# A change to a kernel

A Trainium2 kernel in raw Bass. Each change is traced through the code before it is run; then its result is given, and at the end why.

## The inputs

From the reference program:

~~~python
kernel_name = 'mk_conv_attn_hybrid_d2_conv_nhwc512_r4_12e8d4'
~~~

The reference program's inputs, by name, type and shape:

~~~text
x: float32 [8, 16, 16, 128]
L0_conv_Wf: float32 [128, 16]
L0_conv_bf: float32 [16]
L0_conv_Wg: float32 [128, 16]
L0_conv_bg: float32 [16]
L0_conv_Wh: float32 [128, 16]
L0_conv_bh: float32 [16]
L0_conv_Wv: float32 [16, 128]
L0_conv_bv: float32 [128]
L0_conv_gamma: float32 []
L1_attn_v: float32 [128, 1]
L1_attn_W1: float32 [128, 128]
L1_attn_W2: float32 [128, 128]
L1_attn_W3: float32 [128, 128]
L1_ffn_Wr: float32 [8, 128]
L1_ffn_br: float32 [8]
L1_ffn_W1: float32 [8, 128, 256]
L1_ffn_b1: float32 [8, 256]
L1_ffn_W2: float32 [8, 256, 128]
L1_ffn_b2: float32 [8, 128]
~~~

## The kernel

This version passes the check below. Parts that the changes do not touch are left out, as marked.

~~~python
from contextlib import ExitStack
import numpy as np
import concourse.bass as bass
from concourse import mybir
F32 = mybir.dt.float32
BF16 = mybir.dt.bfloat16
F16 = mybir.dt.float16
I32 = mybir.dt.int32
U32 = mybir.dt.uint32
ALU = mybir.AluOpType
ACT = mybir.ActivationFunctionType
AX_X = mybir.AxisListType.X
P = 128
B = 8
S = 256
D = 128
DH = 16
WIN = 5
OLD = WIN - 1
HALF = S // P
TS = 16
TILES = S // TS
E = 8
HID = 256
# ... lines 25 to 36 stand in the diff
NODE_H = (np.log(22.0) - np.log(1e-8)) / (NODES - 1)
def node_constants():
    a = np.exp(np.log(1e-8) + NODE_H * np.arange(NODES)).astype(np.float32)
    h = np.float32(NODE_H)
    return a, h, float(np.sum(float(h) * np.tanh(a.astype(np.float64))))
def shape_constants():
    a, h, _ = node_constants()
    c = np.zeros((P, 2 * P + 1 + E + W4), np.float32)
    c[:, 0:P] = np.eye(P)
    c[0:NODES, P:2 * P] = h * np.float32(WS)
    c[NODES, P:2 * P] = 1.0
    c[0:NODES, 2 * P] = a / 2
    c[:, 2 * P + 1:2 * P + 1 + E] = np.arange(E)
    for j in range(OLD):
        c[:, 2 * P + 1 + E + j * B:2 * P + 1 + E + (j + 1) * B] = -np.log(OLD - j) * WS
    return c
def build(nc, x, Wf, bf, Wg, bg, Wh, bh, Wv, bv, gamma, v, W1, W2, W3, Wr, br, F1, b1, F2, b2, consts, out):
    K0 = node_constants()[2]
    x_tok_dram = x.rearrange("b h w c -> b (h w) c").rearrange("b (u p) c -> p (b u) c", p=P)
    out_dram = out.rearrange("b h w c -> b (h w) c")
    with ExitStack() as ctx:
        def sb(name, shape, dt=F32):
            return ctx.enter_context(nc.sbuf_tensor(name, shape, dt))
        def pair(name, shape, dt=F32):
            return [sb(f"{name}{i}", shape, dt) for i in range(2)]
        def sem(name):
            return ctx.enter_context(nc.semaphore(name))
        bank = [ctx.enter_context(nc.psum_tensor(f"bank{i}", [P, 512], F32)) for i in range(8)]
        cst = sb("cst", [P, 2 * P + 1 + E + W4])
        ident = cst[:, 0:P]
        fold_w = cst[:, P:2 * P]
        half_nodes = cst[0:NODES, 2 * P:2 * P + 1]
        iota8 = cst[:, 2 * P + 1:2 * P + 1 + E]
        g_init = cst[:, 2 * P + 1 + E:]
# ... lines 71 to 76 left out
        def parts(name, n):
            return [sb(f"{name}_{i}", [P, n], F16) for i in range(2)]
        w2p, w3p, w13p, vp, nvp, wrp = (parts(n, P if n != "wrp" else E) for n in ("w2p", "w3p", "w13p", "vp", "nvp", "wrp"))
        f1p = parts("f1p", E * HID)
        f1s = sb("f1s", [P, E * HID])
# ... lines 82 to 88 left out
        wr_rows = sb("wr_rows", [E, D])
        wrT = sb("wrT", [P, E])
        brb = sb("brb", [P, E])
        f1 = sb("f1", [P, E, HID])
        f2 = sb("f2", [P, UNITS, D])
        b1_rows = sb("b1_rows", [UNITS, P])
        b1T = sb("b1T", [P, UNITS])
        b2s = sb("b2s", [E, D])
# ... lines 97 to 102 left out
        nmax = pair("nmax", [P, HALF])
        esum = pair("esum", [P, HALF])
        rsum = pair("rsum", [P, HALF])
        prob = pair("prob", [P, HALF, S])
        probT = pair("probT", [P, HALF, S])
        ctxT = pair("ctxT", [DH, S])
        t1T = sb("t1T", [P, S, B])
        bst = pair("bst", [P, HALF, 6])
        bmv = pair("bmv", [P, HALF, 2])
        bve = pair("bve", [P, HALF])
        brs = pair("brs", [P, HALF])
        bnm = pair("bnm", [P, HALF])
        hn = pair("hn", [P, HALF, D])
        hT = sb("hT", [P, S + WIN, B])
        hp = [sb(f"hp{i}", [P, S + WIN, B], F16) for i in range(2)]
        hst = pair("hst", [P, STG])
        hpst = [pair(f"hpst{i}_", [P, STG], F16) for i in range(2)]
        Tf = pair("Tf", [P, W5])
        Tp = [pair(f"Tp{i}_", [P, W5], F16) for i in range(2)]
        th = pair("th", [P, W5, 2])
        GF = pair("GF", [P, W4])
# ... lines 124 to 130 stand in the diff
        acc = pair("acc", [P, D])
        mst = sb("mst", [P, 6])
        mmv = sb("mmv", [P, 2])
        mve = sb("mve", [P, 1])
        mrs = sb("mrs", [P, 1])
        xn = sb("xn", [P, D])
        xnT = [pair(f"xnT{i}_", [P, P], F16) for i in range(2)]
        lg = sb("lg", [P, E])
        top = sb("top", [P, 8])
        topi = sb("topi", [P, 8], U32)
        topf = sb("topf", [P, 8])
        mask0 = sb("mask0", [P, E])
        mask = sb("mask", [P, E])
        dl = sb("dl", [P, E])
        ul = sb("ul", [P, E])
        rl = sb("rl", [P, E])
# ... lines 147 to 152 stand in the diff
        hid = pair("hid", [P, P])
        psA = bank[0:2]
        psS = bank[2:4]
# ... lines 156 to 161 stand in the diff
        pads, init = sem("pads"), sem("init")
        xt_ps, xt_sb, xt_sb_act, fg_ps, f_sb, g_sb, hh_ps, hh_sb = (
            sem(n) for n in ("xt_ps", "xt_sb", "xt_sb_act", "fg_ps", "f_sb", "g_sb", "hh_ps", "hh_sb"))
        wt_ps, wt_sb = sem("wt_ps"), sem("wt_sb")
        sc_ps, mx_done, exp_done, rs_done, pn_done = (sem(n) for n in ("sc_ps", "mx_done", "exp_done", "rs_done", "pn_done"))
        pt_ps, pt_sb, cx_ps, cx_sb, o_ps, t1_done = (sem(n) for n in ("pt_ps", "pt_sb", "cx_ps", "cx_sb", "o_ps", "t1_done"))
        tk_ps, bst_done, bmv_done, bve_done, brs_done, bnm_done = (
            sem(n) for n in ("tk_ps", "bst_done", "bmv_done", "bve_done", "brs_done", "bnm_done"))
        hn_done, ht_ps, ht_done = sem("hn_done"), sem("ht_ps"), sem("ht_done")
        hst_loaded = sem("hst_loaded")
        hpst_loaded = [sem(f"hpst_loaded{i}") for i in range(2)]
        h1_done, h2_done = sem("h1_done"), sem("h2_done")
        split, fsplit = sem("split"), sem("fsplit")
        projected = sem("projected")
        t1_ready = sem("t1_ready")
        tf_ready = sem("tf_ready")
        t2_ready = sem("t2_ready")
        score_ready = sem("score_ready")
        th_ready = sem("th_ready")
        crit_ready = sem("crit_ready")
        z_ready = sem("z_ready")
        r1_ready = sem("r1_ready")
        r2_ready = sem("r2_ready")
        g_ready = sem("g_ready")
        f_ready = sem("f_ready")
        y_ready = sem("y_ready")
        yh_ready = sem("yh_ready")
        c_ready = sem("c_ready")
        d_ready = sem("d_ready")
        e_ready = sem("e_ready")
        t2_done, tok_ps, copied, stats, aggr, ve_done, rstd_done, xn_done, xn_ps, xnT_done, xnT2_done, lg_ps = (
            sem(n) for n in ("t2_done", "tok_ps", "copied", "stats", "aggr", "ve_done", "rstd_done", "xn_done",
                             "xn_ps", "xnT_done", "xnT2_done", "lg_ps"))
        lg_done, top_done, topi_done, topf_done, m0_done, mask_done, dl_done, ul_done, rl_done, r2_done, el_done = (
            sem(n) for n in ("lg_done", "top_done", "topi_done", "topf_done", "m0_done", "mask_done", "dl_done",
# ... lines 197 to 202 stand in the diff
        SPLITS = 4 * 2 + 2 + 2
        block = ctx.enter_context(nc.Block())
        def bc(ap, n=WIN):
            return ap.unsqueeze(1).to_broadcast([P, n, B])
        def in5(ap):
            return ap.rearrange("p (w b) -> p w b", b=B)
        def over_tiles(eng, tile):
            for k in range(2):
                tile(k, TS * k, TS, True)
            with eng.Fori(0, (TILES - 2) // 2) as p:
                base = p * (2 * TS)
                tile(2, base + 2 * TS, TS, True)
                tile(3, base + 3 * TS, TS, True)
            tile(TILES, TS * TILES, TS, False)
            tile(TILES + 1, TS * (TILES + 1), ACC_LAG, False)
        def experts_step(k, base, i, last):
            j, jb = k - 1, base - TS
            j2, jb2 = k - 2, base - 2 * TS
            has, has2 = j >= 0 and not last, j2 >= 0
            unit = expert = None
            if i >= LEAD and has:
                unit = (j % 2, jb, i - LEAD)
            if i < LEAD and has2:
                unit = (j2 % 2, jb2, i - LEAD + UNITS)
            if i >= ACC_LAG and (i - ACC_LAG) % 2 == 0 and has:
                expert = (j % 2, jb, (i - ACC_LAG) // 2)
            if i < ACC_LAG and (i - ACC_LAG) % 2 == 0 and has2 and (i + TS - ACC_LAG) // 2 < E:
                expert = (j2 % 2, jb2, (i + TS - ACC_LAG) // 2)
            return ((j % 2, jb) if has else None), unit, expert
        @block.sync
        def _(sp):
# ... lines 234 to 245 left out
            def load(m, base):
                for src, dst, done in staged:
                    flat = src[:, :, :].rearrange("p t b -> p (t b)")
                    sp.dma_start(dst[m % 2][:, :], flat[:, bass.ds(base * B, STG)]).then_inc(done, 16)
            def reload(m, base):
                sp.wait_ge(th_ready, base - TS + 1)
                load(m, base)
            def store(j, base):
                end = base + TS
                sp.wait_ge(acc_done, end)
                sp.wait_ge(b2_done, end)
                sp.dma_start(out_dram[:, bass.ds(base, TS), :], acc[j % 2][:, :]).then_inc(stored, 16)
# ... lines 258 to 261 left out
            for _, _, done in staged:
                sp.wait_ge(done, 16)
            load(3, 3 * TS)
            with sp.Fori(0, (TILES - 4) // 2) as p:
                base = p * (2 * TS)
                for j in range(2):
                    store(j, base + j * TS)
                    reload(j, base + (j + 4) * TS)
            for j in range(TILES - 4, TILES):
                store(j, j * TS)
            sp.wait_ge(stored, (TILES + 1) * TS)
        @block.gpsimd
        def _(pool):
            for t in [hT] + hp:
                pool.memset(t[:, S:S + WIN, :], 0.0).then_inc(pads, 1)
            pool.memset(neghalf[:, :], -0.5).then_inc(pads, 1)
            pool.dma_start(bhc[:, :], bh.rearrange("(p o) -> p o", o=1)).then_inc(ld_bias, 16)
            pool.dma_start(bvc[:, :], bv.rearrange("(p o) -> p o", o=1)).then_inc(ld_bias, 16)
            pool.dma_start(gam[:, :], gamma.partition_broadcast(DH)).then_inc(ld_bias, 16)
            pool.memset(acc[1][:, :], 0.0).then_inc(stored, TS)
            pool.wait_ge(pads, 4)
            for b in range(B):
                pool.wait_ge(bve_done, b + 1)
                pool.tensor_tensor(brs[b % 2][:, :], bve[b % 2][:, :], neghalf[:, :], ALU.pow).then_inc(brs_done, 1)
            pool.tensor_scalar(f1s[:, :], f1[:, :, :].rearrange("p e h -> p (e h)"), WS, None, ALU.mult).then_inc(fsplit, 1)
            pool.wait_ge(fsplit, 1)
            pool.tensor_copy(f1p[0][:, :], f1s[:, :]).then_inc(fsplit, 1)
            pool.wait_ge(fsplit, 2)
            pool.tensor_tensor(f1p[1][:, :], f1s[:, :], f1p[0][:, :], ALU.subtract).then_inc(fsplit, 1)
# ... lines 291 to 299 stand in the diff
            act.dma_start(wfg[:, 0:DH], Wf).then_inc(ld_attn, 16)
            act.dma_start(wfg[:, 32:32 + DH], Wg).then_inc(ld_attn, 16)
            act.dma_start(bfg[0:DH, :], bf.rearrange("(p o) -> p o", o=1)).then_inc(ld_attn, 16)
            act.dma_start(bfg[32:32 + DH, :], bg.rearrange("(p o) -> p o", o=1)).then_inc(ld_attn, 16)
            act.dma_start(wh[:, :], Wh).then_inc(ld_attn, 16)
            act.dma_start(wv[:, :], Wv).then_inc(ld_attn, 16)
            for g in (1, 3):
                act.wait_ge(xt_ps, g + 1)
                act.copy(xT[:, 2 * g:2 * g + 2, :].rearrange("p b s -> p (b s)"), bank[g][:, :]).then_inc(xt_sb_act, 1)
            def copy_g(c):
                act.wait_ge(ld_attn, 16 * 6)
                act.wait_ge(fg_ps, c + 1)
                act.activation(gT[:, 2 * c:2 * c + 2, :].rearrange("p b s -> p (b s)"), bank[6 + c % 2][32:32 + DH, :],
                               ACT.Identity, bias=bfg[32:32 + DH, 0:1]).then_inc(g_sb, 1)
            def copy_hh():
                act.wait_ge(hh_ps, 1)
                act.copy(hh[:, :, :].rearrange("p i d -> p (i d)"), bank[4][:, 0:B * HALF * DH]).then_inc(hh_sb, 1)
            def exp_rows(b):
# ... lines 318 to 320 left out
                for u in range(HALF):
                    act.activation(prob[b % 2][:, u, :], bank[b % 2][:, u * S:(u + 1) * S], ACT.Exp,
                                   bias=nmax[b % 2][:, u:u + 1], accum_out=esum[b % 2][:, u:u + 1]).then_inc(exp_done, 1)
            def copy_probT(b):
# ... lines 325 to 327 left out
                act.copy(probT[b % 2][:, :, :].rearrange("p j n -> p (j n)"), bank[2 + b % 2][:, :]).then_inc(pt_sb, 1)
            def normalise(b):
# ... lines 330 to 333 left out
                for u in range(HALF):
                    act.activation(hn[b % 2][:, u, :], bank[6][:, u * P:(u + 1) * P], ACT.Identity,
                                   bias=bnm[b % 2][:, u:u + 1], scale=brs[b % 2][:, u:u + 1]).then_inc(hn_done, 1)
            def copy_hT(b):
                act.wait_ge(ht_ps, b + 1)
                act.copy(hp[0][:, 0:S, b], bank[7][:, 0:S]).then_inc(h1_done, 1)
                act.copy(hT[:, 0:S, b], bank[7][:, 0:S]).then_inc(ht_done, 1)
            copy_g(0)
            for i in range(B + 4):
# ... lines 343 to 346 left out
                if i == B:
                    act.wait_ge(prep, 2)
                    act.activation(ul[:, :], vrep[:, 0:E], ACT.Gelu)
# ... lines 350 to 352 left out
                    copy_probT(i - 1)
                if 0 <= i - 4 < B:
                    copy_hT(i - 4)
                if 0 <= i - 3 < B:
                    normalise(i - 3)
            def tanh_of_item(p):
                act.activation(Tp[0][p][:, :], psA[p][:, 0:W5], ACT.Tanh, scale=1 / WS).then_inc(t1_ready, 1)
                act.activation(Tf[p][:, :], psA[p][:, 0:W5], ACT.Tanh, scale=1 / WS).then_inc(tf_ready, 1)
            act.wait_ge(projected, 1)
            tanh_of_item(1)
            act.wait_ge(z_ready, 1)
            act.activation(GF[1][0:NODES, :], Z[1][:, :], ACT.Tanh, bias=half_nodes, scale=half_nodes).then_inc(f_ready, 1)
            def tile(k, base, steps, chain):
                for i in range(steps):
                    first = k == 0 and i == 0
                    n = base + i
                    p = (i - 1) % 2
                    early, unit, _ = experts_step(k, base, i, k > TILES)
# ... lines 371 to 390 stand in the diff
                        if i == 8:
                            act.wait_ge(dl_done, jb + TS)
                            act.activation(ul[:, :], dl[:, :], ACT.Tanh, scale=0.5).then_inc(ul_done, TS)
                    if chain and not first:
# ... lines 395 to 400 stand in the diff
        @block.tensor
        def _(pe):
            pe.wait_ge(ld_cst, 16)
            for g in range(4):
                pe.wait_ge(ld_x[g], 16)
                for c in range(4):
                    mm = pe.transpose(bank[g][:, c * P:(c + 1) * P], x_tok[:, 4 * g + c, :], ident)
                mm.then_inc(xt_ps, 1)
            def project_fg(c):
                pe.wait_ge((xt_sb, xt_sb_act)[c % 2], c // 2 + 1)
                if c == 0:
                    pe.wait_ge(ld_attn, 16 * 6)
                    pe.wait_ge(prep, 1)
                if c >= 2:
                    pe.wait_ge(f_sb, c - 1)
                    pe.wait_ge(g_sb, c - 1)
                pe.matmul(bank[6 + c % 2][0:48, :], wfg[:, :], xT[:, 2 * c:2 * c + 2, :].rearrange("p b s -> p (b s)"),
                          start=True, stop=True).then_inc(fg_ps, 1)
            def project_h():
# ... lines 420 to 426 left out
                pe.transpose(bank[5][:, 0:E], wr_rows[:, :], ident[0:E, 0:E])
# ... lines 428 to 463 left out
            def transpose_t1(b):
# ... lines 465 to 468 left out
                for u in range(HALF):
                    mm = pe.transpose(bank[6][:, u * P:(u + 1) * P], t1T[:, u * P:(u + 1) * P, b], ident)
# ... lines 471 to 482 left out
                    project_fg(i + 1)
                if i < B:
                    scores(i)
                if 0 <= i - 3 < B:
                    transpose_t1(i - 3)
                if 0 <= i - 2 < B:
                    context(i - 2)
                if 0 <= i - 4 < B:
                    transpose_h(i - 4)
                if i == 0:
                    project_h()
                if 0 <= i - 1 < B:
                    transpose_prob(i - 1)
                if 0 <= i - 2 < B:
                    project_out(i - 2)
            pe.wait_ge(pads, 3)
            pe.wait_ge(h1_done, B)
            pe.wait_ge(h2_done, B)
# ... lines 501 to 506 stand in the diff
                                   stop=(stop and n == len(which) - 1))
                return mm
            w2w, w3w, w13w, vw, nvw = ([t[:, :] for t in w] for w in (w2p, w3p, w13p, vp, nvp))
            def h_parts(k, i, steps):
                if k < 2:
                    return [hp[j][:, k * TS + i:k * TS + i + steps, :].rearrange("p t b -> p (t b)") for j in range(2)]
                return [hpst[j][k % 2][:, i * B:(i + steps) * B] for j in range(2)]
            product(psA[1][:, 0:W5], w2w, h_parts(0, 0, WIN), True, True).then_inc(projected, 1)
            def early_work(i, par, jb):
                if i == 0:
                    pe.wait_ge(t2_done, jb + TS)
                    pe.transpose(psT[:, 0:P], t2T[:, :, :].rearrange("p b t -> p (b t)"), ident).then_inc(tok_ps, TS)
                if i == 3:
                    pe.wait_ge(xn_done, jb + TS)
                    pe.transpose(psT[:, 0:P], xn[:, :], ident).then_inc(xn_ps, TS)
                if i == 5:
                    pe.wait_ge(xnT_done, jb + TS)
                    pe.wait_ge(xnT2_done, jb + TS)
                    for n, (i3, j2) in enumerate(PRODUCTS):
                        mm = pe.matmul(psT[:, 0:E], xnT[j2][par][:, :], wrp[i3][:, :], start=(n == 0),
                                       stop=(n == len(PRODUCTS) - 1))
                    mm.then_inc(lg_ps, TS)
                if i == 11:
                    pe.wait_ge(comb_done, jb + TS)
                    pe.transpose(psT[0:E, 0:P], comb[par][:, :], ident).then_inc(ct_ps, TS)
                if i == 13:
                    pe.wait_ge(ct_done, jb + TS)
                    pe.matmul(psT[:, 0:P], combT[:, :], b2s[:, :], start=True, stop=True).then_inc(b2_ps, TS)
            def tile(k, base, steps, chain):
                for i in range(steps):
                    first = k == 0 and i == 0
                    n = base + i
                    p = (i - 1) % 2
# ... lines 540 to 556 stand in the diff
                                pe.wait_ge(done, base - TS)
                        if first:
                            pe.wait_ge(tf_ready, 1)
# ... lines 560 to 574 stand in the diff
                            if k == 1 and u == 0:
# ... lines 576 to 586 stand in the diff
                                       start=(half == 0), stop=(half == HH - 1))
                        if half == HH - 1:
                            mm.then_inc(down_ps, 2)
                    if early:
                        early_work(i, *early)
            over_tiles(pe, tile)
        @block.vector
        def _(dve):
            def split2(whole, to, done):
                dve.tensor_scalar(to[0][:, :], whole, WS, None, ALU.mult).then_inc(split, 1)
                dve.wait_ge(split, done + 1)
                dve.scalar_tensor_tensor(to[1][:, :], whole, WS, to[0][:, :], ALU.mult, ALU.subtract).then_inc(split, 1)
                return done + 2
            dve.memset(wfg[:, DH:32], 0.0).then_inc(prep, 1)
            for g in (0, 2):
                dve.wait_ge(xt_ps, g + 1)
                dve.tensor_copy(xT[:, 2 * g:2 * g + 2, :].rearrange("p b s -> p (b s)"), bank[g][:, :]).then_inc(xt_sb, 1)
            dve.wait_ge(ld_w, 16 * 4)
            dve.tensor_copy(vrep[:, :], vcol[:, 0:1].to_broadcast([P, P])).then_inc(prep, 1)
            dve.tensor_tensor(w13[:, :], w1[:, :], w3[:, :], ALU.add).then_inc(prep, 1)
            def copy_f(c):
                dve.wait_ge(ld_attn, 16 * 6)
                dve.wait_ge(fg_ps, c + 1)
                dve.tensor_scalar(fT[:, 2 * c:2 * c + 2, :].rearrange("p b s -> p (b s)"), bank[6 + c % 2][0:DH, :],
                                  bfg[0:DH, 0:1], None, ALU.add).then_inc(f_sb, 1)
            copy_f(0)
            def split_weights():
# ... lines 614 to 618 left out
                for i in range(2):
                    dve.tensor_scalar(nvp[i][:, :], vp[i][:, :], -1.0, None, ALU.mult).then_inc(split, 1)
# ... lines 621 to 627 left out
            def normalise_prob(b):
                dve.wait_ge(exp_done, 2 * (b + 1))
                dve.reciprocal(rsum[b % 2][:, :], esum[b % 2][:, :]).then_inc(rs_done, 1)
                dve.wait_ge(rs_done, b + 1)
                for u in range(HALF):
                    ins = dve.tensor_scalar(prob[b % 2][:, u, :], prob[b % 2][:, u, :], rsum[b % 2][:, u:u + 1], None,
                                            ALU.mult)
                ins.then_inc(pn_done, 1)
            def context(b):
# ... lines 637 to 640 left out
                dve.tensor_scalar(ctxT[b % 2][:, :], bank[4][0:DH, 0:S], bhc[:, 0:1], gam[:, 0:1], ALU.add, ALU.mult
                                  ).then_inc(cx_sb, 1)
            def residual(b):
                dve.wait_ge(o_ps, b + 1)
                dve.scalar_tensor_tensor(t1T[:, :, b], bank[5][:, 0:S], bvc[:, 0:1], xT[:, b, :], ALU.add, ALU.add
                                         ).then_inc(t1_done, 1)
            def moments(b):
# ... lines 648 to 657 left out
                if b >= 2:
                    dve.wait_ge(brs_done, b - 1)
                dve.tensor_scalar(bve[b % 2][:, :], bmv[b % 2][:, :, 1], EPS, None, ALU.add).then_inc(bve_done, 1)
            def shift(b):
                dve.wait_ge(brs_done, b + 1)
                if b >= 2:
                    dve.wait_ge(hn_done, 2 * (b - 1))
                dve.scalar_tensor_tensor(bnm[b % 2][:, :], bmv[b % 2][:, :, 0], -1.0, brs[b % 2][:, :], ALU.mult,
                                         ALU.mult).then_inc(bnm_done, 1)
            def second_part_h(b):
                dve.wait_ge(ht_ps, b + 1)
                dve.wait_ge(h1_done, b + 1)
                dve.wait_ge(ht_done, b + 1)
                dve.tensor_tensor(hp[1][:, 0:S, b], bank[7][:, 0:S], hp[0][:, 0:S, b], ALU.subtract).then_inc(h2_done, 1)
            def initial_state():
                for q in range(2):
                    dve.memset(th[q][:, :, 0], 0.0).then_inc(init, 1)
                    dve.memset(th[q][:, W4:W5, 1], 1.0).then_inc(init, 1)
# ... lines 676 to 683 stand in the diff
                if i < B:
                    row_max(i)
                if 0 <= i - 3 < B:
                    moments(i - 3)
                if 0 <= i - 2 < B:
                    context(i - 2)
                if i < B:
                    normalise_prob(i)
                if 0 <= i - 3 < B:
                    shift(i - 3)
                if 0 <= i - 2 < B:
                    residual(i - 2)
                if 0 <= i - 4 < B:
                    second_part_h(i - 4)
                if i == 0:
                    done = split_weights()
                if i == 1:
                    dve.wait_ge(wt_ps, 1)
                    dve.tensor_copy(wrT[:, :], bank[5][:, 0:E]).then_inc(prep, 1)
                    dve.tensor_copy(b1T[:, :], bank[5][:, 64:64 + UNITS]).then_inc(wt_sb, 1)
                    dve.wait_ge(prep, 4)
                    split2(wrT[:, :], wrp, done)
                if i == B + 1:
                    initial_state()
            dve.wait_ge(init, 9)
            dve.tensor_copy(GF[1][NODES:P, :], g_init[NODES:P, :]).then_inc(g_ready, 1)
            dve.wait_ge(tf_ready, 1)
            dve.wait_ge(t1_ready, 1)
            dve.tensor_tensor(Tp[1][1][:, :], Tf[1][:, :], Tp[0][1][:, :], ALU.subtract).then_inc(t2_ready, 1)
            dve.wait_ge(ht_done, B)
            dve.tensor_copy(ybuf[0][:, 0, :], hT[:, 0, :]).then_inc(y_ready, 1)
            for side, ready in ((0, d_ready), (1, e_ready)):
                dve.tensor_scalar(DE[0][:, :, side].rearrange("p (w b) -> p w b", b=B), bc(hT[:, 0, :]), 0.5, None,
# ... lines 717 to 741 stand in the diff
                                      ).then_inc(xnT2_done, TS)
                if i == 6:
# ... lines 744 to 750 stand in the diff
                    dve.wait_ge(top_done, n)
                    dve.max_index(topi[:, :], top[:, :], lg[:, :]).then_inc(topi_done, TS)
                    dve.tensor_scalar(dl[:, :], lg[:, :], top[:, 0:1], None, ALU.subtract).then_inc(dl_done, TS)
# ... lines 754 to 792 stand in the diff
                                                CC[frm][:, B:W5 + B, 1].rearrange("p (w b) -> p w b", b=B), by,
                                                bc(yh[:, :]), ALU.mult, ALU.add)
            def add_expert(par, jb, e):
                dve.wait_ge(down_ps, jb + 2 * (e + 1))
                if e == 0:
                    dve.wait_ge(comb_done, jb + TS)
                    dve.wait_ge(copied, jb + TS)
                else:
                    dve.wait_ge(acc_done, jb + 2 * e)
                if e == (B2_STEP + 1 - ACC_LAG) // 2:
                    dve.wait_ge(b2_done, jb + TS)
                dve.scalar_tensor_tensor(acc[par][:, :], psO[e % 2][:, 0:D], comb[par][:, e:e + 1], acc[par][:, :],
                                         ALU.mult, ALU.add).then_inc(acc_done, 2)
            def tile(k, base, steps, chain):
                for i in range(steps):
                    n = base + i
                    p, q = (i - 1) % 2, i % 2
                    early, _, expert = experts_step(k, base, i, k > TILES)
                    if chain and not (k == 0 and i == 0):
                        dve.wait_ge(tf_ready, n + 1)
                        dve.tensor_tensor(Tp[1][p][:, :], Tf[p][:, :], Tp[0][p][:, :], ALU.subtract
                                          ).then_inc(t2_ready, 1)
                        if not (k == 0 and i == 1):
                            halves(p, q, 1, 0.5).then_inc(e_ready, 1)
                    def other():
                        if expert:
# ... lines 819 to 840 stand in the diff
                        h = hT[:, k * TS + i, :] if k < 2 else hst[k % 2][:, i * B:(i + 1) * B]
# ... lines 842 to 847 stand in the diff
                        dve.wait_ge(c_ready, n)
                        dve.wait_ge(yh_ready, n)
                        halves(q, p, 0, -0.5).then_inc(d_ready, 1)
            over_tiles(dve, tile)
_INS = ["x", "L0_conv_Wf", "L0_conv_bf", "L0_conv_Wg", "L0_conv_bg", "L0_conv_Wh", "L0_conv_bh", "L0_conv_Wv",
        "L0_conv_bv", "L0_conv_gamma", "L1_attn_v", "L1_attn_W1", "L1_attn_W2", "L1_attn_W3", "L1_ffn_Wr",
        "L1_ffn_br", "L1_ffn_W1", "L1_ffn_b1", "L1_ffn_W2", "L1_ffn_b2"]
def kernel(**inputs):
    import numpy as _np
    import concourse.bacc as _bacc
    from concourse import mybir as _mybir
    from concourse.bass_utils import run_bass_kernel_spmd as _run
    nc = _bacc.Bacc("TRN2", target_bir_lowering=False, num_devices=1)
    arrays, args = {}, []
    for name in _INS:
        a = _np.ascontiguousarray(inputs[name])
        arrays[f"in_{name}_dram"] = a
        args.append(nc.dram_tensor(f"in_{name}_dram", a.shape, _mybir.dt.from_np(a.dtype), kind="ExternalInput").ap())
# ... lines 866 to 872 left out
~~~

## The check

Each version is built for the chip and then run in the instruction-level simulator with its race detector on. The run must end, and the outputs must be finite and agree with the reference within bounds. A version can fail by a data race, a semaphore race, a deadlock, NaN or inf, wrong values, a read of memory that it has not written, or a refusal by the build. The simulator fills memory that was never written with NaN and refuses most reads of bytes that still belong to an earlier tile. The race detector takes semaphore waits and drains, with what follows from them, as order. Queue order serves between TensorE's matmuls and transposes, except in the row-tile case below; on another engine it does not order a compute instruction's write after an earlier compute instruction's read, whatever the distance. It also counts as data races, when nothing orders them, two engines on one PSUM bank and 32-partition quadrant, reads included; two matmuls from different row tiles of one tiling mode into one bank and quadrant; and two Pool instructions in which different Q7 cores both read or both write the same 16 partitions, the cores being counted from each operand's start partition. A wait on an engine's compute instruction covers its earlier compute instructions. Most reads of SBUF or PSUM bytes last written under another tensor's name are refused, padding included.

## Change 1, to the kernel above

~~~diff
--- before.py
+++ after.py
@@ -25,12 +25,12 @@
 HH = HID // P
 UNITS = E * HH
 LEAD = 7
-ACC_LAG = 12
+ACC_LAG = 11
 W5 = WIN * B
 W4 = OLD * B
 HCOLS = (S + WIN) * B
 STG = (TS + WIN) * B
-B2_STEP = 15
+B2_STEP = 14
 EPS = 1e-5
 WS = 64.0
 NODES = 64
@@ -124,7 +124,8 @@
         Z = pair("Z", [NODES, W4])
         DE = pair("DE", [P, W5, 2])
         CC = pair("CC", [P, W5 + B, 2])
-        Rp = [pair(f"Rp{i}_", [P, B], F16) for i in range(2)]
+        C16 = pair("C16", [P, B, 2], F16)
+        R2 = pair("R2", [P, B], F16)
         yh = sb("yh", [P, B])
         ybuf = pair("ybuf", [P, TS, B])
         t2T = sb("t2T", [P, B, TS])
@@ -147,6 +148,7 @@
         el = sb("el", [P, E])
         es = sb("es", [P, 1])
         ers = sb("ers", [P, 1])
+        rprob = sb("rprob", [P, E])
         r2 = sb("r2", [P, E])
         comb = pair("comb", [P, E])
         combT = sb("combT", [E, P])
@@ -156,6 +158,8 @@
         psH = bank[4]
         psO = bank[5:7]
         psT = bank[7]
+        def hidden(k, u):
+            return (psA if k >= TILES and u % 2 else [psH] * 2)[0][:, 0:P]
         ld_cst, ld_w, ld_attn, ld_bias, ld_ffn = (sem(n) for n in ("ld_cst", "ld_w", "ld_attn", "ld_bias", "ld_ffn"))
         ld_x = [sem(f"ld_x{g}") for g in range(4)]
         prep = sem("prep")
@@ -197,6 +201,7 @@
                              "ul_done", "rl_done", "r2_done", "el_done"))
         es_done, ers_done, comb_done, ct_ps, ct_done, b2_ps, b2_done = (
             sem(n) for n in ("es_done", "ers_done", "comb_done", "ct_ps", "ct_done", "b2_ps", "b2_done"))
+        prob_done = sem("prob_done")
         up_ps, gelu_done = sem("up_ps"), sem("gelu_done")
         down_ps, acc_done = sem("down_ps"), sem("acc_done")
         stored = sem("stored")
@@ -291,9 +296,22 @@
             def tile(k, base, steps, chain):
                 early, _, _ = experts_step(k, base, 0, k > TILES)
                 if early:
-                    jb = early[1]
+                    par, jb = early
+                    pool.wait_ge(y_ready, jb + TS)
+                    t1 = t1T[:, :, :].rearrange("p t b -> p (t b)")[:, bass.ds(jb * B, TS * B)]
+                    pool.tensor_tensor(t2T[:, :, :].rearrange("p b t -> p t b"), in5(t1), ybuf[par][:, :, :], ALU.add
+                                       ).then_inc(t2_done, TS)
                     pool.wait_ge(ve_done, jb + TS)
                     pool.tensor_tensor(mrs[:, :], mve[:, :], neghalf[:, 0:1], ALU.pow).then_inc(rstd_done, TS)
+                    pool.wait_ge(rstd_done, jb + TS)
+                    pool.wait_ge(copied, jb + TS)
+                    pool.tensor_scalar(xn[:, :], acc[par][:, :], mmv[:, 0:1], mrs[:, 0:1], ALU.subtract, ALU.mult
+                                       ).then_inc(xn_done, TS)
+                    pool.wait_ge(ers_done, jb + TS)
+                    pool.tensor_scalar(rprob[:, :], el[:, :], ers[:, 0:1], None, ALU.mult).then_inc(prob_done, TS)
+                    pool.wait_ge(mask_done, jb + TS)
+                    pool.wait_ge(prob_done, jb + TS)
+                    pool.tensor_tensor(comb[par][:, :], rprob[:, :], mask[:, :], ALU.mult).then_inc(comb_done, TS)
             over_tiles(pool, tile)
         @block.scalar
         def _(act):
@@ -371,20 +389,8 @@
                     if chain and not first:
                         act.wait_ge(projected, n + 1)
                         tanh_of_item(p)
-                    _, before, _ = (experts_step(k, base, i - 1, k > TILES) if i else
-                                    experts_step(k - 1, base - TS, TS - 1, k - 1 > TILES))
-                    if before:
-                        jp, jb, u = before
-                        act.wait_ge(up_ps, jb + u + 1)
-                        act.activation(hid[u % 2][:, :], psH[:, 0:P], ACT.Gelu, bias=b1T[:, u:u + 1], scale=1 / WS
-                                       ).then_inc(gelu_done, 1)
                     if early:
                         par, jb = early
-                        if i == 1:
-                            act.wait_ge(stats, jb + TS)
-                            if k >= 2:
-                                act.wait_ge(stored, jb)
-                            act.copy(acc[par][:, :], psT[:, 0:P]).then_inc(copied, TS)
                         if i == 4:
                             act.wait_ge(xn_ps, jb + TS)
                             act.copy(xnT[0][par][:, :], psT[:, 0:P]).then_inc(xnT_done, TS)
@@ -395,6 +401,20 @@
                         act.wait_ge(score_ready, n)
                         act.activation(th[p][:, 0:W4, 1], psS[p][:, 0:W4], ACT.Tanh, bias=-K0 / 2, scale=0.5 / WS
                                        ).then_inc(th_ready, 1)
+                    if early and i == 1:
+                        act.wait_ge(stats, jb + TS)
+                        if k >= 2:
+                            act.wait_ge(stored, jb)
+                        act.copy(acc[par][:, :], psT[:, 0:P]).then_inc(copied, TS)
+                    if early and i == 8:
+                        act.wait_ge(ul_done, jb + TS)
+                        act.activation(rl[:, :], ul[:, :], ACT.Identity, bias=1.0, scale=-1.0).then_inc(rl_done, TS)
+                    if unit:
+                        jp, jb, u = unit
+                        act.wait_ge(up_ps, jb + u + 1)
+                        act.activation(hid[u % 2][:, :], hidden(k, u), ACT.Gelu, bias=b1T[:, u:u + 1], scale=1 / WS
+                                       ).then_inc(gelu_done, 1)
+                    if chain and not first:
                         act.wait_ge(z_ready, n + 1)
                         act.activation(GF[p][0:NODES, :], Z[p][:, :], ACT.Tanh, bias=half_nodes, scale=half_nodes).then_inc(f_ready, 1)
             over_tiles(act, tile)
@@ -501,6 +521,7 @@
             pe.wait_ge(exp_done, 2 * B)
             pe.wait_ge(split, SPLITS)
             PRODUCTS = [(0, 0), (1, 0), (0, 1)]
+            ALL_PRODUCTS = PRODUCTS + [(1, 1)]
             def product(out, weight, data, start, stop, which=PRODUCTS):
                 for n, (i, j) in enumerate(which):
                     mm = pe.matmul(out, weight[i], data[j], start=(start and n == 0),
@@ -540,17 +561,14 @@
                     early, unit, _ = experts_step(k, base, i, k > TILES)
                     q = i % 2
                     if chain and not first:
-                        relu = [bc(Rp[j][p][:, :]) for j in range(2)]
+                        relu = [bc(C16[p][:, :, 1]), bc(R2[p][:, :])]
                         pe.wait_ge(r1_ready, n)
-                        product(in5(psA[p][:, 0:W5]), w3w, relu, False, False, PRODUCTS[:2])
+                        product(in5(psA[p][:, 0:W5]), w3w, relu, False, False, ALL_PRODUCTS[:2])
                         pe.wait_ge(r2_ready, n)
-                        product(in5(psA[p][:, 0:W5]), w3w, relu, False, True, PRODUCTS[2:]).then_inc(projected, 1)
-                        pe.wait_ge(f_ready, n)
-                        pe.wait_ge(g_ready, n)
-                        pe.matmul(psS[p][:, 0:W4], fold_w, GF[1 - p][:, :], start=False, stop=False)
-                        tanh4 = [Tp[j][p][:, 0:W4] for j in range(2)]
-                        pe.wait_ge(t1_ready, n + 1)
-                        product(psS[p][:, 0:W4], vw, tanh4, False, False, PRODUCTS[:2])
+                        product(in5(psA[p][:, 0:W5]), w3w, relu, False, True, ALL_PRODUCTS[2:]).then_inc(projected, 1)
+                        if k == 0 and i == 1:
+                            pe.wait_ge(t2_ready, 1)
+                        product(psS[p][:, 0:W4], nvw, [Tp[j][1 - p][:, B:W5] for j in range(2)], True, False)
                     if chain:
                         if i == 0 and k > 1:
                             for done in hpst_loaded:
@@ -560,15 +578,21 @@
                         product(psA[q][:, 0:W5], w2w, h_parts(k, i + 1, WIN), True, False)
                         product(in5(psA[q][:, 0:W5]), w13w, [bc(h) for h in h_parts(k, i, 1)],
                                 False, False)
+                    if chain and not first:
+                        pe.wait_ge(g_ready, n)
+                        pe.wait_ge(f_ready, n)
+                        pe.matmul(psS[p][:, 0:W4], fold_w, GF[1 - p][:, :], start=False, stop=False)
+                        tanh4 = [Tp[j][p][:, 0:W4] for j in range(2)]
+                        pe.wait_ge(t1_ready, n + 1)
+                        product(psS[p][:, 0:W4], vw, tanh4, False, False, PRODUCTS[:2])
                         pe.wait_ge(t2_ready, n + 1)
-                    if chain and not first:
                         product(psS[p][:, 0:W4], vw, tanh4, False, True, PRODUCTS[2:]).then_inc(score_ready, 1)
-                    if chain:
-                        product(psS[q][:, 0:W4], nvw, [Tp[j][1 - q][:, B:W5] for j in range(2)], True, False)
                     _, before, _ = (experts_step(k, base, i - 1, k > TILES) if i else
                                     experts_step(k - 1, base - TS, TS - 1, k - 1 > TILES))
-                    if before:
+                    if before and not (k >= TILES and unit):
                         pe.wait_ge(gelu_done, before[1] + before[2] + 1)
+                    elif before:
+                        pe.wait_ge(gelu_done, before[1] + before[2] + (1 if k == TILES and i == 0 else 0))
                     if unit:
                         jp, jb, u = unit
                         if not before:
@@ -576,11 +600,12 @@
                                 pe.wait_ge(fsplit, 3)
                             else:
                                 pe.wait_ge(gelu_done, jb + u)
-                        product(psH[:, 0:P], [f1p[m][:, u * P:(u + 1) * P] for m in range(2)],
+                        product(hidden(k, u), [f1p[m][:, u * P:(u + 1) * P] for m in range(2)],
                                 [xnT[m][jp][:, :] for m in range(2)], True, True).then_inc(up_ps, 1)
                     if before:
                         jp, jb, u = before
                         e, half = u // HH, u % HH
+                        pe.wait_ge(gelu_done, jb + u + 1)
                         if half == 0 and not (k == 1 and e < 2):
                             pe.wait_ge(acc_done, jb + 2 * (e - 2) + 2)
                         mm = pe.matmul(psO[e % 2][:, 0:D], hid[u % 2][:, :], f2[:, u, :],
@@ -676,8 +701,8 @@
                     dve.memset(CC[q][:, :, :], 0.0).then_inc(init, 1)
                     dve.memset(GF[q][NODES:P, :], 0.0).then_inc(init, 1)
                     dve.memset(Z[q][:, :], 1.0).then_inc(z_ready if q == 1 else init, 1)
-                dve.memset(Rp[0][0][:, :], 0.0).then_inc(r1_ready, 1)
-                dve.memset(Rp[1][0][:, :], 0.0).then_inc(r2_ready, 1)
+                dve.memset(C16[0][:, :, :], 0.0).then_inc(r1_ready, 1)
+                dve.memset(R2[0][:, :], 0.0).then_inc(r2_ready, 1)
             for i in range(B + 4):
                 if i < 3:
                     copy_f(i + 1)
@@ -717,25 +742,14 @@
                                   ALU.mult).then_inc(ready, 1)
             def early_work(i, par, jb, other):
                 n = jb + TS
-                if i == 0:
-                    dve.wait_ge(y_ready, n)
-                    t1 = t1T[:, :, :].rearrange("p t b -> p (t b)")[:, bass.ds(jb * B, TS * B)]
-                    dve.tensor_tensor(t2T[:, :, :].rearrange("p b t -> p t b"), in5(t1), ybuf[par][:, :, :], ALU.add
-                                      ).then_inc(t2_done, TS)
                 if i == 1:
                     dve.wait_ge(tok_ps, n)
                     dve.bn_stats(mst[:, :], psT[:, 0:P]).then_inc(stats, TS)
                 if i == 2:
                     dve.wait_ge(stats, n)
                     dve.bn_aggr(mmv[:, :], mst[:, :]).then_inc(aggr, TS)
-                    other()
                     dve.wait_ge(aggr, n)
                     dve.tensor_scalar(mve[:, :], mmv[:, 1:2], EPS, None, ALU.add).then_inc(ve_done, TS)
-                if i == 3:
-                    dve.wait_ge(rstd_done, n)
-                    dve.wait_ge(copied, n)
-                    dve.tensor_scalar(xn[:, :], acc[par][:, :], mmv[:, 0:1], mrs[:, 0:1], ALU.subtract, ALU.mult
-                                      ).then_inc(xn_done, TS)
                 if i == 5:
                     dve.wait_ge(xnT_done, n)
                     dve.tensor_tensor(xnT[1][par][:, :], psT[:, 0:P], xnT[0][par][:, :], ALU.subtract
@@ -744,7 +758,6 @@
                     dve.wait_ge(lg_ps, n)
                     dve.scalar_tensor_tensor(lg[:, :], psT[:, 0:E], 1 / WS, brb[:, :], ALU.mult, ALU.add
                                              ).then_inc(lg_done, TS)
-                    other()
                     dve.wait_ge(lg_done, n)
                     dve.max(top[:, :], lg[:, :]).then_inc(top_done, TS)
                 if i == 7:
@@ -754,39 +767,31 @@
                 if i == 8:
                     dve.wait_ge(topi_done, n)
                     dve.tensor_copy(topf[:, :], topi[:, :]).then_inc(topf_done, TS)
-                    other()
                     dve.wait_ge(topf_done, n)
                     dve.tensor_scalar(mask0[:, :], iota8, topf[:, 0:1], None, ALU.is_equal).then_inc(m0_done, TS)
                 if i == 9:
-                    dve.wait_ge(ul_done, n)
-                    dve.tensor_scalar(rl[:, :], ul[:, :], -1.0, 1.0, ALU.mult, ALU.add).then_inc(rl_done, TS)
+                    dve.wait_ge(rl_done, n)
+                    dve.reciprocal(r2[:, :], rl[:, :]).then_inc(r2_done, TS)
+                    other()
+                    dve.wait_ge(r2_done, n)
+                    dve.scalar_tensor_tensor(el[:, :], ul[:, :], 1.0, r2[:, :], ALU.add, ALU.mult).then_inc(el_done, TS)
                     dve.wait_ge(m0_done, n)
                     dve.scalar_tensor_tensor(mask[:, :], iota8, topf[:, 1:2], mask0[:, :], ALU.is_equal, ALU.add
                                              ).then_inc(mask_done, TS)
-                    dve.wait_ge(rl_done, n)
-                    dve.reciprocal(r2[:, :], rl[:, :]).then_inc(r2_done, TS)
                 if i == 10:
-                    dve.wait_ge(r2_done, n)
-                    dve.scalar_tensor_tensor(el[:, :], ul[:, :], 1.0, r2[:, :], ALU.add, ALU.mult).then_inc(el_done, TS)
-                    other()
                     dve.wait_ge(el_done, n)
                     dve.reduce_sum(es[:, :], el[:, :], AX_X).then_inc(es_done, TS)
-                if i == 11:
                     dve.wait_ge(es_done, n)
                     dve.reciprocal(ers[:, :], es[:, :]).then_inc(ers_done, TS)
-                    dve.wait_ge(ers_done, n)
-                    dve.wait_ge(mask_done, n)
-                    dve.scalar_tensor_tensor(comb[par][:, :], el[:, :], ers[:, 0:1], mask[:, :], ALU.mult, ALU.mult
-                                             ).then_inc(comb_done, TS)
-                if i == 13:
+                if i == 12:
                     dve.wait_ge(ct_ps, n)
                     dve.tensor_copy(combT[:, :], psT[0:E, 0:P]).then_inc(ct_done, TS)
                 if i == B2_STEP:
                     dve.wait_ge(b2_ps, n)
                     dve.wait_ge(acc_done, jb + 2 * ((i - ACC_LAG + 1) // 2))
                     dve.tensor_tensor(acc[par][:, :], acc[par][:, :], psT[:, 0:P], ALU.add).then_inc(b2_done, TS)
-            def mix(p, a, b):
-                flat = [t[p][:, a:b, :].rearrange("p c two -> p (c two)") for t in (CC, th, DE)]
+            def mix(p, a, b, out=None):
+                flat = [t[:, a:b, :].rearrange("p c two -> p (c two)") for t in (out or CC[p], th[p], DE[p])]
                 return dve.tensor_tensor_scan(flat[0], flat[1], flat[2], 0.0, ALU.mult, ALU.add)
             def halves(to, frm, side, by):
                 return dve.scalar_tensor_tensor(DE[to][:, :, side].rearrange("p (w b) -> p w b", b=B),
@@ -819,22 +824,20 @@
                             add_expert(*expert)
                     if early:
                         early_work(i, *early, other)
-                    if not (early and i in (2, 6, 8, 10)):
+                    if not (early and i == 9):
                         other()
                     if chain and not (k == 0 and i == 0):
                         dve.wait_ge(th_ready, n)
                         dve.wait_ge(d_ready, n)
                         dve.wait_ge(e_ready, n)
+                        mix(p, 0, B, C16[q]).then_inc(r1_ready, 1)
                         mix(p, 0, B).then_inc(crit_ready, 1)
                         dve.scalar_tensor_tensor(Z[p][:, 0:W4 - B], th[p][0:NODES, B:W4, 1], -1.0,
                                                  th[p][0:NODES, B:W4, 1], ALU.mult, ALU.max).then_inc(z_ready, 1)
                         attended = CC[p][:, 0:B, 1]
                         dve.wait_ge(crit_ready, n)
-                        dve.tensor_scalar(Rp[0][q][:, :], attended, 0.0, None, ALU.max).then_inc(r1_ready, 1)
-                        dve.tensor_scalar(GF[p][NODES:P, 0:W4 - B], psS[p][NODES:P, B:W4], -K0 * WS, 0.0, ALU.add, ALU.min
-                                          ).then_inc(g_ready, 1)
                         dve.wait_ge(r1_ready, n + 1)
-                        dve.scalar_tensor_tensor(Rp[1][q][:, :], attended, 0.0, Rp[0][q][:, :], ALU.max, ALU.subtract
+                        dve.scalar_tensor_tensor(R2[q][:, :], attended, 0.0, C16[q][:, :, 1], ALU.max, ALU.subtract
                                                  ).then_inc(r2_ready, 1)
                         if i == 0 and k > 1:
                             dve.wait_ge(hst_loaded, base - TS)
@@ -842,6 +845,8 @@
                         y = ybuf[k % 2][:, i, :]
                         dve.scalar_tensor_tensor(y, attended, 0.0, h, ALU.max, ALU.add
                                                  ).then_inc(y_ready, 1)
+                        dve.tensor_scalar(GF[p][NODES:P, 0:W4 - B], psS[p][NODES:P, B:W4], -K0 * WS, 0.0, ALU.add, ALU.min
+                                          ).then_inc(g_ready, 1)
                         mix(p, B, W5).then_inc(c_ready, 1)
                         dve.wait_ge(y_ready, n + 1)
                         dve.tensor_scalar(yh[:, :], y, 0.5, None, ALU.mult).then_inc(yh_ready, 1)
~~~

### Trace

1. Hunks in order.
 - ACC_LAG goes 12→11 and B2_STEP 15→14.
 - `Rp` becomes `C16` (fp16, [P,8,2] pair) and `R2`. `rprob` and semaphore `prob_done` are new.
 - `hidden(k,u)` chooses bank 0 (`psA[0]`) or bank 4 (`psH`).
 - Pool gains t2T, xn, rprob and comb.
 - ACT: gelu moves into the unit's own step, the acc copy moves after th, and `rl` is new on ACT.
 - PE: ALL_PRODUCTS is new; the nvw product moves to the next step; fold/vw move after the psA products; gelu waits are relaxed for k>=TILES.
 - DVE: memsets change; t2T, xn and comb are removed; router steps are regrouped; `mix` gets `out`; GF moves after y.

2. Expert schedule. Experts fall on odd i: i=11,13,15 give e=0,1,2, and i=1,3,5,7,9 of the next tile give (i+5)//2 = 3..7. All eight appear, and the last tile has 11 steps (0..10), which includes i=9. B2 at i=14 waits `acc_done` jb+2*(4//2)=jb+4, which is e=1 at i=13. The guard `e == (B2_STEP + 1 - ACC_LAG) // 2` is 2, and e=2 runs at i=15. `b2_ps` comes from PE step 13, which waits `ct_done` from DVE i=12, which waits `ct_ps` from PE step 11. That order has no cycle. Expert 0 at i=11 needs down_ps jb+2: unit 1 is raised at i=8 and goes down at i=9.

3. `other()` now runs inside early_work only at i=9, and the guard skips exactly i==9 when early. Expert 7 is therefore added once. In the last tile early is None, so it is added once there too.

4. Does C16 carry the right value without the relu? It holds attended in fp16, and R2 = max(attended,0) − C16. For negative attended R2 is −C16, exact in fp16. ALL_PRODUCTS[:2] covers (0,0),(1,0) and [2:] covers (0,1),(1,1), so the low weight part also multiplies R2 and cancels. The sum is w3·relu. The fourth product is what makes this hold.

5. Counts of r1/r2. The memset of C16[0] gives r1=1 and that of R2[0] gives r2=1. At n=1 PE waits for 1 and reads C16[0], R2[0], both written. DVE at n=1 writes C16[1], r1=2, and waits `r1_ready, n + 1`=2 before R2[1]. At n=255 PE waits for 255, from DVE step 254. Next overwrite of C16[q] at n+2: DVE waits th_ready n+2 ← score_ready n+2 ← PE past its reads at n+1, where it also waited r2_ready, covering DVE's own read of C16.

6. `mix` with `out`: flat shapes are all [P,16]. `crit_ready` n still covers attended. Do the extra reads of th[p] and DE[p] leave a hazard? They precede the CC mix on the queue, and crit_ready is waited, so later writers inherit them. The scan mixes an fp16 output with fp32 inputs; no printed rule forbids it, and R2 absorbs its rounding.

7. psS. At step n PE now starts psS[p] with nvw. Its last readers are ACT th and DVE GF at n−2. PE has waited `r2_ready, n`, incremented by DVE step n−1, after GF of n−2 on that queue and after th_ready. Neither bank 2 nor 3 collides. At n=1 bank 2 is free since PE waited tf_ready 1 from ACT. nvw reads Tp[1−p], item n−1: n=1 waits t2_ready 1, and later steps inherit t2_ready n from step n−1. ACT writes Tp[p] at n, the other buffer; its rewrite at n+1 waits projected n+2, after nvw of n.

8. psA. Step n overwrites psA[q], read by ACT tanh at n−1. PE waited `t2_ready` n in step n−1, which follows tf_ready n. The start flag falls on this bank only. Closed for n=0 by tf_ready 1.

9. GF. The DVE half is written at n with g_ready n+1; PE waits g_ready and f_ready n at step n and reads GF[1−p], counts aligned with the initial 1s. Rewriting GF[p] at n+2 follows score_ready n+2, past the read at n+1.

10. Gelu in its own step. For k<TILES PE step n waits for the previous unit's gelu, then raises up_ps, and ACT takes it before the z wait. PE's step n+1 needs gelu of n, which ACT does without any PE step n+1 output. No cycle. hid[u%2] is rewritten by unit u+2 after up_ps of u+2, issued after down of u.

11. Tail banks. k=16,i=0: unit 9 → bank 0, before=unit 8, and the wait is the full count, jb+9. Bank 0's last reader, ACT tanh at n=255, is covered by t2_ready 256. i=1: unit 10 → bank 4, waits jb+9, so unit 8 is read. i=7: unit 0 → bank 4, waits through unit 14. i=8: unit 1 → bank 0, waits through unit 15. k=17,i=0: unit 9 → bank 0, waits jb+8, so unit 7 is done. At k=17,i=7 there is no unit and the wait is full. Down adds `gelu_done, jb + u + 1`. ACT uses the same k and u, hence the same bank.

12. Pool block. y_ready jb+16 is base, set by DVE step base−1. At k=1 that is 16, counting the initial 1 plus 15 steps. t2T of the former tile was read by PE before tok_ps → stats → ve_done, already waited by Pool. xn waits rstd_done and copied; mmv is covered by ve_done, whose increment follows `aggr`. xn's former reader precedes lg_ps, on the way to ers_done. rprob waits ers_done; comb waits mask_done and prob_done. All operands are SBUF starting at partition 0, so each Q7 core keeps its own rows, and the Trainium skill's GPSIMD reference bars only PSUM.

13. What replaces removed DVE order? DVE waits comb_done at e=0, i=11, covering all Pool reads of ybuf, mmv, el, ers and mask before their next writes. Pool's next-tile y_ready closes its own rprob and mrs rewrites. comb[par] is rewritten two tiles later, after expert 7 at the intermediate tile's i=9, covered by y_ready.

14. psT, bank 7: bn_stats → stats → ACT copy → copied → Pool xn → PE i=3 → ACT i=4 → DVE i=5 → PE i=5 → DVE i=6, then comb_done → PE i=11 → DVE i=12 → PE i=13 → DVE i=14. The next tile's transpose waits t2_done, which follows y_ready from DVE step 15, past B2. One engine at a time.

15. Router. ACT makes ul after dl_done, waits ul_done, makes rl = 1−ul. DVE i=9 waits rl_done, and r2_done before el. Values match the old form. bias=1.0 is a float like the passing `bias=-K0 / 2`. rprob = el·ers and comb = rprob·mask equal the former product.

16. Weighing. Nothing printed fails. The riskiest access is the tail write of `hidden` into bank 0, closed by t2_ready 256 and the gelu counts; next is nvw into psS[p], closed by `r2_ready, n`. Residual doubt is the fp16 scan output and the constant bias. The forecast is a pass.

Verdict before the run: it passes the check (chance of passing: 80 in 100).

### Result

The version passed the check.

## Why change 1 passed

A near version failed with a data race:

~~~text
RaceCondition: Single-core race (core 0)
WRITE(Tp1_1) without proper synchronization with prior op READ(Tp1_1) which is PE instruction #158, but this WRITE is only synchronized with PE instructions through #145.
Prior Instruction I-1449 :  PE Matmult out=[dt.float32@bank2_set:[[512, 128], [1, 32]]] in=[dt.float16@Tp1_1_set+8:[[40, 128], [1, 32]], dt.float16@nvp_0_set:[[128, 128], [1, 128]]] start_tensor_calc=False stop_tensor_calc=False tile_size=(128, 128) tile_position=(0, 0) 
[cut]
~~~

From that version to this one:

~~~diff
--- before.py
+++ after.py
@@ -567,4 +567,6 @@
                         pe.wait_ge(r2_ready, n)
                         product(in5(psA[p][:, 0:W5]), w3w, relu, False, True, ALL_PRODUCTS[2:]).then_inc(projected, 1)
+                        if k == 0 and i == 1:
+                            pe.wait_ge(t2_ready, 1)
                         product(psS[p][:, 0:W4], nvw, [Tp[j][1 - p][:, B:W5] for j in range(2)], True, False)
                     if chain:
~~~

The easiest place to break is the first `nvw` product. Before the change it stood behind `pe.wait_ge(t2_ready, n + 1)` under plain `if chain`, which at n=0 waited for 1. Now that wait runs only under `if chain and not first`, and the product runs earlier in step n. At n=1, p=0, so the product reads `Tp[j][1]`. `Tp[1][1]` comes from the DVE subtract before the tile loop, which raises `t2_ready` to 1. The `r1_ready` and `r2_ready` waits for 1 are met by memsets issued before that subtract, and `tf_ready` 1 covers only ACT. Only `if k == 0 and i == 1: pe.wait_ge(t2_ready, 1)` orders the read. From n=2 on, PE step n-1 has already waited `t2_ready` n.

The near version lacks exactly that `if` and its wait. Its message names I-1449 reading `Tp1_1_set+8` with `nvp_0` into bank2: the third matmul of this product, into `psS[0]`. The unsynchronized write is likely the pre-loop subtract. The later write at n=2 waits `tf_ready` 3, which follows `projected` 3 and so the n=1 reads. The deciding rule is the check's: waits and what follows from them give the order. PE and DVE had none here.

On a chip. No chip run of this version is shown, and a pass in the simulator leaves that open.

The trace in hindsight. Step 7 decided it: "n=1 waits t2_ready 1, and later steps inherit t2_ready n from step n−1". The near run confirms that the added wait is needed.

Step 8 is false at the first trips: "PE waited `t2_ready` n in step n−1" does not hold for n=1, since step 0 has no such wait, and "Closed for n=0 by tf_ready 1" names the wrong trip. At n=0 PE writes bank 0, while `tanh_of_item(1)` read bank 1. The `tf_ready` 1 wait protects the bank 1 write at n=1, and `exp_done` 2*B covers bank 0 at n=0.

The pass settles for the check the two doubts named in step 16: the fp16 scan output, which rested on no printed rule, and the constant `bias=1.0`.

To carry over. When a product moves ahead of a wait that also ran on the first trip, and that wait becomes conditional, check what orders the first read of the buffer filled before the loop, apart from the steady-state chain.
